# A change to a kernel

A Trainium2 kernel in raw Bass. Each change is traced through the code before it is run; then its result is given, and at the end why.

## The inputs

The reference program's inputs, by name, type and shape:

~~~text
x: float32 [32, 128, 128]
ctx_1024: float32 [32, 128, 128]
g_xattn: float32 [2]
g_ffn: float32 [2]
L0_xattn_w_sim: float32 [384]
L0_xattn_b_sim: float32 [1]
L0_xattn_W_qv: float32 [512, 128]
L0_xattn_b_qv: float32 [128]
L0_ffn_gate_weight: float32 [64, 128]
L0_ffn_e_bias: float32 [64]
L0_ffn_w1: float32 [64, 64, 128]
L0_ffn_w2: float32 [64, 128, 64]
L0_ffn_w3: float32 [64, 64, 128]
L0_ffn_shared_gate: float32 [128, 128]
L0_ffn_shared_up: float32 [128, 128]
L0_ffn_shared_down: float32 [128, 128]
L1_xattn_Wq: float32 [128, 128]
L1_xattn_bq: float32 [128]
L1_xattn_Wk: float32 [128, 128]
L1_xattn_bk: float32 [128]
L1_xattn_Wv: float32 [128, 128]
L1_xattn_bv: float32 [128]
L1_xattn_Wo: float32 [128, 128]
L1_xattn_bo: float32 [128]
L1_ffn_router_w: float32 [8, 128]
L1_ffn_router_bias: float32 [8]
L1_ffn_sw1: float32 [128, 256]
L1_ffn_sw3: float32 [128, 256]
L1_ffn_sw2: float32 [256, 128]
L1_ffn_ew1: float32 [8, 128, 128]
L1_ffn_ew2: float32 [8, 128, 128]
~~~

## The kernel

This version passes the check below. Parts that the changes do not touch are left out, as marked.

~~~python
from contextlib import ExitStack
import concourse.bass as bass
from concourse import mybir
F32 = mybir.dt.float32
BF16 = mybir.dt.bfloat16
I32 = mybir.dt.int32
ALU = mybir.AluOpType
ACT = mybir.ActivationFunctionType
AX = mybir.AxisListType
P = 128
NT = 32
QT = 4
NQ = NT // QT
E0 = 64
# ... lines 15 to 17 left out
NPAIR = E0 // 2
# ... lines 19 to 21 left out
EPS = 1e-5
# ... lines 23 to 27 left out
def at(t, n=P):
    return slice(t * n, (t + 1) * n) if isinstance(t, int) else bass.ds(t * n, n)
def after(eng, sem, t, per=1):
    if isinstance(t, int) and t < 0:
        return
    eng.wait_ge(sem, t * per + per)
def hold(eng, passed):
    eng.sem_inc(passed, 1)
def pipeline(eng, count, ring, stages):
    last = max(lag for lag, _ in stages)
    first = -(-(last + ring) // ring) * ring
    turns = (count - first) // ring
    def one(s):
        for lag, step in stages:
            t = s - lag
            if 0 <= t < count:
                step(t, t % ring, t // ring)
    for s in range(first):
        one(s)
    with eng.Fori(0, turns) as i:
        for v in range(ring):
            for lag, step in stages:
                c = first + v - lag
                step(i * ring + c, c % ring, i + c // ring)
    for s in range(first + turns * ring, count + last):
        one(s)
def build(nc, A, out, dbg=None):
    ctx = ExitStack()
    with ctx:
# ... lines 57 to 59 left out
        def sem(name):
            if name not in sems:
                sems[name] = ctx.enter_context(nc.semaphore(name))
            return sems[name]
        bank = [ctx.enter_context(nc.psum_tensor(f"bank{k}", [P, 512], F32)) for k in range(8)]
        rows_dram = nc.dram_tensor("token_rows", (NT * P, ROW), F32).ap()
        acc_dram = [nc.dram_tensor(f"expert_sums{j}", (NROWS, P), F32).ap() for j in range(2)]
        x_all = sb("x_all", NT * P)
        xT_all = sb("xT_all", NT * P)
        kT_all = sb("kT_all", NT * P)
        v_all = sb("v_all", NT * P)
# ... lines 71 to 96 left out
        bk = sb("bk", 1)
# ... lines 98 to 101 left out
        wT = sb("wT", 8 * P)
        GATE, SG, SU, SD, WQ, WK, WV, WO = range(8)
# ... lines 104 to 115 left out
        def carve(cols, dt=F32):
            words = cols if dt in (F32, I32) else (cols + 1) // 2
            a = arena[:, used[0]:used[0] + words]
            used[0] += words
            assert used[0] <= 26200, used[0]
            return a if dt == F32 else a.bitcast(dt)
        RA = 4
        ctx_in = [carve(P) for _ in range(RA)]
        xn = [carve(P) for _ in range(RA)]
        eT = [carve(P) for _ in range(RA)]
        cT = [carve(P) for _ in range(RA)]
        cw = [carve(P) for _ in range(RA)]
        st = [carve(6) for _ in range(RA)]
        mv = [carve(2) for _ in range(RA)]
        ve = [carve(1) for _ in range(RA)]
# ... lines 131 to 148 left out
        st1 = [carve(6) for _ in range(RA)]
        mv1 = [carve(2) for _ in range(RA)]
        ve1 = [carve(1) for _ in range(RA)]
        rstd1 = [carve(1) for _ in range(RA)]
        xn1 = [carve(P) for _ in range(RA)]
        xn1T = [carve(P) for _ in range(RA)]
        end_a = used[0]
        logits = carve(NT * E0)
# ... lines 157 to 186 left out
        slot_row = carve(E0)
        gidx = carve(E0, I32)
# ... lines 189 to 212 stand in the diff
        a1 = [carve(P) for _ in range(2)]
        x2 = [carve(P) for _ in range(2)]
        cst = [carve(6) for _ in range(2)]
        cmv = [carve(2) for _ in range(2)]
        cve = [carve(1) for _ in range(2)]
# ... lines 218 to 232 left out
        RD = 4
        dst = [carve(6) for _ in range(RD)]
        dmv = [carve(2) for _ in range(RD)]
        dve_ = [carve(1) for _ in range(RD)]
# ... lines 237 to 251 left out
        sleft = carve(NT * 14)
        fh = [carve(512) for _ in range(2)]
# ... lines 254 to 261 stand in the diff
        block = ctx.enter_context(nc.Block())
        IDENT_OK, ZEROS_OK, ROWV_OK, WCOL_OK, CONSTS_OK = 2, 5, 6, 8, 31
        BQV_OK, WQV_OK, BO_OK, WO_OK, SD_OK, HEAD_OK, SW_OK = 1, 2, 3, 4, 5, 6, 8
        @block.sync
        def _(sp):
            xd = A["x"].rearrange("t p d -> p t d")
            xv = x_all[:, :].rearrange("p (t d) -> p t d", d=P)
            sp.dma_start(xv[:, 0:8, :], xd[:, 0:8, :]).then_inc(sem("x_first"), 16)
            for name, o, n in (("L0_xattn_b_qv", BQV, 128), ("L0_ffn_e_bias", EB, 64), ("L1_xattn_bo", BO, 128),
                               ("L1_ffn_router_bias", RB, 8), ("L0_xattn_b_sim", BSIM, 1), ("g_xattn", GX, 2),
                               ("g_ffn", GF, 2)):
                sp.dma_start(rowin[0:1, o:o + n], A[name].rearrange("(a d) -> a d", a=1)).then_inc(sem("rows_in"), 16)
            sp.dma_start(wcol[:, :], A["L0_xattn_w_sim"].rearrange("(c p) -> p c", p=P),
                         allow_slow_non_contiguous=True).then_inc(sem("cols_in"), 16)
            for name, dst_ in (("L1_xattn_bq", bq), ("L1_xattn_bk", bk), ("L1_xattn_bv", bv)):
                sp.dma_start(dst_[:, :], A[name].rearrange("(p c) -> p c", c=1)).then_inc(sem("cols_in"), 16)
            sp.dma_start(wqv[:, :].rearrange("p (c n) -> p c n", c=4),
                         A["L0_xattn_W_qv"].rearrange("(c p) n -> p c n", p=P)).then_inc(sem("wqv_in"), 16)
            wn = wnat[:, :].rearrange("p (k d) -> p k d", d=P)
            sp.dma_start(wn[0:E0, GATE, :], A["L0_ffn_gate_weight"]).then_inc(sem("wnat_in"), 16)
            for name, k in (("L0_ffn_shared_gate", SG), ("L0_ffn_shared_up", SU), ("L0_ffn_shared_down", SD),
                            ("L1_xattn_Wq", WQ), ("L1_xattn_Wk", WK), ("L1_xattn_Wv", WV), ("L1_xattn_Wo", WO)):
                sp.dma_start(wn[:, k, :], A[name]).then_inc(sem("wnat_in"), 16)
            sp.dma_start(rw_nat[0:E1, :], A["L1_ffn_router_w"]).then_inc(sem("wnat_in"), 16)
            sp.dma_start(xv[:, 8:NT, :], xd[:, 8:NT, :]).then_inc(sem("x_rest"), 16)
            def ctx_tile(t, u, r):
                after(sp, sem("hqT_done"), t - RA)
                sp.dma_start(ctx_in[u], A["ctx_1024"][t:t + 1, :, :].rearrange("t p d -> p (t d)") if isinstance(t, int)
                             else A["ctx_1024"][bass.ds(t, 1), :, :].rearrange("t p d -> p (t d)")
                             ).then_inc(sem(f"ctx_in{u}"), 16)
# ... lines 292 to 298 stand in the diff
                for k in range(3):
                    sp.dma_start(av[:, k * 1408:(k + 1) * 1408], zeros[:, :]).then_inc(sem("acc_zero"), 16)
            sp.dma_start(sw1[:, :], A["L1_ffn_sw1"]).then_inc(sem("w_late"), 16)
            sp.dma_start(sw3[:, :], A["L1_ffn_sw3"]).then_inc(sem("w_late"), 16)
            sp.dma_start(sw2[:, :].rearrange("p (c n) -> p c n", c=2),
                         A["L1_ffn_sw2"].rearrange("(c p) n -> p c n", p=P)).then_inc(sem("w_late"), 16)
            sp.dma_start(ew1[:, :].rearrange("p (e n) -> p e n", e=E1),
# ... lines 306 to 320 stand in the diff
            def expert_weights(t, u, r):
                after(sp, sem("w2T_psum"), t - 2)
                for w, dst_ in (("L0_ffn_w1", w1n), ("L0_ffn_w3", w3n)):
                    src = A[w].rearrange("e f d -> (e f) d")
                    sp.dma_start(dst_[u], src[at(t), :]).then_inc(sem(f"w_in{u}"), 16)
                src = A["L0_ffn_w2"]
                e2 = src[2 * t:2 * t + 2] if isinstance(t, int) else src[bass.ds(t * 2, 2)]
                sp.dma_start(w2n[u].rearrange("p (e f) -> p e f", e=2),
                             e2.rearrange("e d f -> d e f")).then_inc(sem(f"w_in{u}"), 16)
            pipeline(sp, NPAIR, 2, [(0, expert_weights)])
            sp.wait_ge(sem("acc_done0"), 16 * NPAIR)
            sp.wait_ge(sem("acc_done1"), 16 * NPAIR)
# ... lines 333 to 338 left out
            with sp.Fori(0, NQ) as q:
                sp.wait_ge(sem("y_added"), 1 + ((q * E1 + E1) * QT))
# ... lines 341 to 343 left out
            sp.wait_ge(sem("out_done"), 16 * NQ)
            if dbg:
                for k, v in dbg.items():
                    sp.dma_start(v, {"x_all": x_all, "kT_all": kT_all, "v_all": v_all, "slot_tok": slot_tok, "cnt": cnt,
# ... lines 348 to 350 left out
        def _(pool):
            k = [0]
            def link(ins):
# ... lines 354 to 359 stand in the diff
            assert k[0] == IDENT_OK
# ... lines 361 to 367 left out
            pool.wait_ge(sem("cols_in"), 16 * 4)
# ... lines 369 to 404 left out
            def a_pow(t, u, r):
                after(pool, sem("ve_done"), t, 3)
                pool.tensor_tensor(rstd[u], ve[u], half_pow[:, 0:1], ALU.pow).then_inc(sem("rstd_done"), 1)
            def a_gmax(t, u, r):
                pool.wait_ge(sem("max_steps"), t * 3 + 2)
                hold(pool, sem("pool_passed"))
                pool.partition_all_reduce(gmax[u], msim[u], P, bass.bass_isa.ReduceOp.max).then_inc(sem("gmax_done"), 1)
            def a_bias(t, u, r):
                after(pool, sem("x1_done"), t - RA)
                if isinstance(t, int) and t == 0:
                    pool.wait_ge(sem("scaled"), BQV_OK)
                pool.tensor_tensor(xb[u], x_all[:, at(t)], bqv_row[:, :], ALU.add).then_inc(sem("xb_done"), 1)
            def a_pow1(t, u, r):
                after(pool, sem("ve1_done"), t, 3)
                pool.tensor_tensor(rstd1[u], ve1[u], half_pow[:, 0:1], ALU.pow).then_inc(sem("rstd1_done"), 1)
            def a_keep(t, u, r):
# ... lines 421 to 432 stand in the diff
                for j in range(QT):
                    c = q * (QT * E0) + j * E0
                    pool.wait_ge(sem("s_done"), q * QT + (j + 1))
                    pool.tensor_tensor(s_bf[:, bass.ds(c + E0, E0)], s_bf[:, bass.ds(c, E0)],
                                       m_bf[:, bass.ds(c, E0)], ALU.add).then_inc(sem("s_done"), 1)
            for s_ in ("acc_zero",):
                pool.wait_ge(sem(s_), 16 * 6)
            pool.wait_ge(sem("wr_out"), 16)
# ... lines 441 to 447 stand in the diff
                                            in_offset=bass.IndirectOffsetOnAxis(ap=gi[u][:, j:j + 1], axis=0)
                                            ).then_inc(sem(f"xe_in{u}"), 16)
            def scatter(t, u, r):
                after(pool, sem("ye_done"), t)
                for j in range(2):
                    after(pool, sem(f"acc_done{j}"), t - 1, 16)
                    hold(pool, sem("pool_passed"))
# ... lines 455 to 462 stand in the diff
                after(pool, sem("x2_done"), t - 2)
                pool.tensor_tensor(x2[u], a0[u], a1[u], ALU.add).then_inc(sem("x2a"), 1)
                after(pool, sem("x2a"), t)
                pool.tensor_tensor(x_all[:, at(t)], x2[u], x_all[:, at(t)], ALU.add).then_inc(sem("x2_done"), 1)
            def c_pow(t, u, r):
                after(pool, sem("cve_done"), t, 3)
                pool.tensor_tensor(crs[u], cve[u], half_pow[:, 0:1], ALU.pow).then_inc(sem("crs_done"), 1)
# ... lines 470 to 486 left out
                after(pool, sem("dve_done"), t, 3)
# ... lines 488 to 493 left out
        def _(pe):
            def T(dst_, src, n=P):
                return pe.transpose(dst_, src, ident[0:n, 0:n])
# ... lines 497 to 510 left out
            pe.wait_ge(sem("scaled"), BO_OK)
            pe.wait_ge(sem("scaled"), WQV_OK)
            def a_T(t, u, r):
# ... lines 514 to 519 left out
            def a_S(t, u, r):
# ... lines 521 to 526 left out
            def a_PT(t, u, r):
# ... lines 528 to 530 left out
            def a_HC(t, u, r):
# ... lines 532 to 536 left out
            def a_HQ(t, u, r):
                after(pe, sem("pT_done"), t)
                after(pe, sem("hq_done"), t - 1)
                pe.matmul(bank[3][:, 0:P], ctx_in[u], pT[u], start=True, stop=True).then_inc(sem("hqT_done"), 1)
            def a_OUT(t, u, r):
# ... lines 542 to 548 left out
                after(pe, sem("ehT_done"), t)
# ... lines 550 to 580 stand in the diff
            pe.wait_ge(sem("x1_done"), NT)
# ... lines 582 to 587 left out
            with pe.Fori(0, NQ) as q:
                pe.wait_ge(sem("s_done"), q * QT + (QT + 1))
                pe.wait_ge(sem("key_done"), 1 + (q))
# ... lines 591 to 601 left out
                m.then_inc(sem("lists_psum"), 1)
            pe.wait_ge(sem("s_done"), NT + 1)
            pe.wait_ge(sem("key_done"), 1 + (NQ))
            pe.matmul(bank[5][:, 0:E0], ones_bf[:, :], s_bf[:, NT * E0:(NT + 1) * E0], start=True, stop=True
                      ).then_inc(sem("cnt_psum"), 1)
# ... lines 607 to 634 stand in the diff
                after(pe, sem("w2T_done"), t - 1, 2)
                T(bank[1][:, 0:P], w2n[u]).then_inc(sem("w2T_psum"), 1)
            def b_X(t, u, r):
                after(pe, sem(f"xe_in{u}"), r, 32)
                after(pe, sem("xeT_done"), t - 1)
                T(bank[2][:, 0:P], xe[u][:, 0:P])
                T(bank[2][:, P:2 * P], xe[u][:, ROW:ROW + P]).then_inc(sem("xeT_psum"), 1)
            def b_H(t, u, r):
# ... lines 643 to 645 left out
                for j in range(2):
                    m = pe.matmul(bank[3][:, j * P:(j + 1) * P], xeT[u][:, j * P:(j + 1) * P],
                                  w13T[u][:, j * P:(j + 1) * P], start=True, stop=True)
                m.then_inc(sem("h_psum"), 1)
            def b_HT(t, u, r):
                after(pe, sem("hh_done"), t)
                after(pe, sem("hhT_done"), t - 1)
                T(bank[4][:, 0:P], hh[u]).then_inc(sem("hhT_psum"), 1)
            def b_Y(t, u, r):
                after(pe, sem("hhT_done"), t)
# ... lines 656 to 662 stand in the diff
                after(pe, sem("cxn_done"), t)
                after(pe, sem("cxT_done"), t - 1)
                T(bank[0][:, 0:P], cxn[u]).then_inc(sem("cxT_psum"), 1)
            def c_Q(t, u, r):
                after(pe, sem("cxT_done"), t)
                after(pe, sem("qm_done"), t - 1)
                pe.matmul(bank[1][:, 0:P], wT[:, WQ * P:(WQ + 1) * P], cxT[u], start=True, stop=True
# ... lines 670 to 709 left out
            pe.wait_ge(sem("scaled"), WO_OK)
# ... lines 711 to 733 left out
            pe.wait_ge(sem("scaled"), SW_OK)
            with pe.Fori(0, NQ) as q:
                xq = xT_all[:, bass.ds(q * 512, 512)]
                for c in range(2):
                    pe.wait_ge(sem("fh_done"), 1 + (q * 2 + c))
# ... lines 739 to 741 left out
                pe.wait_ge(sem("fh_done"), 1 + (q * 2 + 2))
                pe.wait_ge(sem("fx_done"), 1 + (q))
# ... lines 744 to 747 left out
                m.then_inc(sem("fy_psum"), 1)
            pe.wait_ge(sem("fx_done"), 1 + (NQ))
            with pe.Fori(0, NQ) as q:
                xq = xT_all[:, bass.ds(q * 512, 512)]
                def up(e):
                    if e >= 0:
                        pe.wait_ge(sem("eh_done"), 1 + (q * E1 + (e - 1) if e >= 1 else q * E1))
# ... lines 755 to 757 left out
                    pe.wait_ge(sem("eh_done"), 1 + (q * E1 + (e + 1)))
                    if e >= 1:
                        pe.wait_ge(sem("y_added"), 1 + ((q * E1 + (e - 1)) * QT))
                    else:
                        pe.wait_ge(sem("y_added"), 1 + (q * (E1 * QT)))
# ... lines 763 to 765 left out
                    m.then_inc(sem("ey_psum"), 1)
# ... lines 767 to 772 left out
        def _(act):
# ... lines 774 to 778 left out
            act.activation(wT[:, 0:E0], bank[0][:, 0:E0], ACT.Copy).then_inc(sem("wT_done"), 1)
            act.activation(wT[:, P:4 * P], bank[0][:, P:4 * P], ACT.Copy).then_inc(sem("wT_done"), 1)
            act.activation(wT[:, 4 * P:8 * P], bank[1][:, :], ACT.Copy).then_inc(sem("wT_done"), 1)
            act.activation(rwT[:, 0:E1], bank[2][:, 0:E1], ACT.Copy).then_inc(sem("wT_done"), 1)
# ... lines 783 to 788 stand in the diff
                after(act, sem("max_steps"), t, 3)
                after(act, sem("prn_done"), t - RA)
                act.activation(pr[u], bank[1][:, 0:P], ACT.Exp, bias=nb[u], accum_out=ssum[u]
                               ).then_inc(sem("pr_done"), 1)
            def a_eb(t, u, r):
                after(act, sem("ngmax_done"), t)
                after(act, sem("hc_psum"), t - RA)
                act.activation(eb[u], msim[u].broadcast_to([P, P]), ACT.Exp, bias=ngmax[u]).then_inc(sem("eb_done"), 1)
            def a_prn(t, u, r):
                after(act, sem("rs_done"), t)
                after(act, sem("pT_psum"), t - RA)
                act.activation(prn[u], pr[u], ACT.Copy, scale=rs[u]).then_inc(sem("prn_done"), 1)
            def a_pT(t, u, r):
                after(act, sem("pT_psum"), t)
                after(act, sem("hqT_done"), t - RA)
                act.activation(pT[u], bank[2][:, 0:P], ACT.Copy).then_inc(sem("pT_done"), 1)
            def a_hq(t, u, r):
                after(act, sem("hqT_done"), t)
                after(act, sem("out_psum"), t - RA)
                act.activation(hq[u], bank[3][:, 0:P], ACT.Copy).then_inc(sem("hq_done"), 1)
            def a_x1T(t, u, r):
                after(act, sem("xn1T_psum"), t)
                after(act, sem("lg_psum"), t - RA)
                after(act, sem("xT_kept"), t - RA)
# ... lines 813 to 844 stand in the diff
                act.activation(w13T[u].rearrange("p (e k f) -> p k e f", e=2, k=2),
                               bank[0][:, 0:2 * P].rearrange("p (k e f) -> p k e f", k=2, e=2), ACT.Copy
                               ).then_inc(sem("w13T_done"), 1)
            def b_xeT(t, u, r):
                after(act, sem("xeT_psum"), t)
                after(act, sem("h_psum"), t - 2)
                act.activation(xeT[u], bank[2][:, 0:2 * P], ACT.Copy).then_inc(sem("xeT_done"), 1)
            def b_silu(t, u, r):
                after(act, sem("h_psum"), t)
                after(act, sem("hh_done"), t - 2)
                act.activation(sil[u].rearrange("p (e f) -> p e f", e=2),
                               bank[3][:, 0:2 * P].rearrange("p (e k f) -> p e k f", e=2, k=2)[:, :, 0, :], ACT.Silu
                               ).then_inc(sem("sil_done"), 1)
            def b_hhT(t, u, r):
# ... lines 859 to 865 stand in the diff
                act.activation(cxT[u], bank[0][:, 0:P], ACT.Copy).then_inc(sem("cxT_done"), 1)
# ... lines 867 to 870 left out
            def c_ppT(t, u, g):
                act.wait_ge(sem("ppT_psum"), t * 4 + (g + 1))
                after(act, sem("pv_psum"), t - 2)
                act.activation(ppT[u][:, g * 512:(g + 1) * 512], bank[4 + g % 2][:, :], ACT.Copy
# ... lines 875 to 895 left out
                    act.wait_ge(sem("fh_done"), 1 + (q * 2 + c))
# ... lines 897 to 900 left out
                    act.wait_ge(sem("ey_psum"), 1 + (q * E1 + (e - 1) if e >= 1 else q * E1))
                    act.activation(eh[e % 2], bank[5 + e % 2][:, :], ACT.Gelu).then_inc(sem("eh_done"), 1)
        @block.vector
        def _(dve):
# ... lines 905 to 913 left out
            dve.tensor_scalar(bqv_row[:, :], rowv[:, BQV:BQV + P], th[:, 0:1], None, ALU.mult
                              ).then_inc(sem("scaled"), 1)
            dve.wait_ge(sem("wqv_in"), 16)
            dve.tensor_scalar(wqv[:, :], wqv[:, :], th[:, 0:1], None, ALU.mult).then_inc(sem("scaled"), 1)
            dve.wait_ge(sem("bvo_psum"), 1)
            link(dve.tensor_tensor(bo_row[:, :], bank[3][:, 0:P], rowv[:, BO:BO + P], ALU.add))
            dve.tensor_scalar(bo_row[:, :], bo_row[:, :], th[:, 1:2], None, ALU.mult).then_inc(sem("scaled"), 1)
            dve.tensor_scalar(wT[:, WO * P:(WO + 1) * P], wT[:, WO * P:(WO + 1) * P], th[:, 1:2], None, ALU.mult
                              ).then_inc(sem("scaled"), 1)
            dve.tensor_scalar(wT[:, SD * P:(SD + 1) * P], wT[:, SD * P:(SD + 1) * P], th[:, 2:3], None, ALU.mult
                              ).then_inc(sem("scaled"), 1)
            dve.wait_ge(sem("pool_setup"), CONSTS_OK)
            link(dve.tensor_scalar(imod8[:, :], imod8[:, :], 7, None, ALU.bitwise_and))
# ... lines 927 to 944 stand in the diff
                dve.tensor_scalar(xn[u], x_all[:, at(t)], mv[u][:, 0:1], rstd[u], ALU.subtract, ALU.mult
                                  ).then_inc(sem("xn_done"), 1)
            def a_cw(t, u, r):
                dve.wait_ge(sem("eT_done"), t * 2 + 1)
                after(dve, sem("sim_psum"), t - RA)
                dve.tensor_scalar(cw[u], cT[u], wcol[:, 2:3], wcol[:, 0:1], ALU.mult, ALU.add
                                  ).then_inc(sem("cw_done"), 1)
# ... lines 952 to 959 stand in the diff
            def a_rs(t, u, r):
                after(dve, sem("pr_done"), t)
                dve.reciprocal(rs[u], ssum[u]).then_inc(sem("rs_done"), 1)
# ... lines 963 to 973 stand in the diff
            def a_eh(t, u, r):
                after(dve, sem("hq_done"), t)
                dve.tensor_tensor(ehT[u], eT[u], hq[u], ALU.mult).then_inc(sem("ehT_done"), 1)
            def a_x1(t, u, r):
# ... lines 978 to 993 stand in the diff
            link(dve.tensor_tensor(v3(sfc, E0), v3(sc, E0), eb_b, ALU.add))
# ... lines 995 to 1029 left out
                hold(dve, sem("dve_passed"))
# ... lines 1031 to 1034 left out
                hold(dve, sem("dve_passed"))
# ... lines 1036 to 1043 left out
                hold(dve, sem("dve_passed"))
# ... lines 1045 to 1047 left out
                hold(dve, sem("dve_passed"))
# ... lines 1049 to 1075 left out
                                         ).then_inc(sem("key_done"), 1)
                dve.wait_ge(sem("key_done"), 1 + (q + 1))
# ... lines 1078 to 1081 left out
                dve.wait_ge(sem("lists_psum"), 1 + (q))
# ... lines 1083 to 1100 left out
            dve.wait_ge(sem("lists_psum"), 1 + (NQ))
# ... lines 1102 to 1115 left out
            link(dve.tensor_reduce(slot_tok[:, :].rearrange("p (g e) -> p g e", g=8),
                                   tbl[0][:, :].rearrange("p (g b e) -> p g e b", g=8, b=8), AX.X, ALU.add))
# ... lines 1118 to 1121 left out
            link(dve.tensor_scalar(slot_row[:, :], slot_tok[:, :], dump_row[:, 0:1], None, ALU.subtract))
            link(dve.tensor_tensor(slot_row[:, :], slot_row[:, :], filled[:, :], ALU.mult))
# ... lines 1124 to 1138 stand in the diff
                after(dve, sem("w2T_psum"), t)
                after(dve, sem("y_psum"), t - 2)
                dve.tensor_copy(w2T[u][0:F0, 0:P], bank[1][0:F0, 0:P]).then_inc(sem("w2T_done"), 1)
                dve.tensor_copy(w2T[u][F0:P, P:2 * P], bank[1][F0:P, 0:P]).then_inc(sem("w2T_done"), 1)
            def b_hh(t, u, r):
                after(dve, sem("sil_done"), t)
                after(dve, sem("hhT_psum"), t - 2)
                dve.tensor_tensor(hh[u].rearrange("p (e f) -> p e f", e=2),
                                  bank[3][:, 0:2 * P].rearrange("p (e k f) -> p e k f", e=2, k=2)[:, :, 1, :],
                                  sil[u].rearrange("p (e f) -> p e f", e=2), ALU.mult).then_inc(sem("hh_done"), 1)
            def b_gi(t, u, r):
                after(dve, sem(f"xe_in{u}"), r - 1, 32)
                dve.tensor_copy(gi[u], gidx[:, at(t, 2)]).then_inc(sem("gi_done"), 1)
# ... lines 1152 to 1158 stand in the diff
                    col = j * ROW + P + e
                    w = xe[u][:, col:col + 1] if isinstance(t, int) else xe[u][:, bass.ds(col, 1)]
# ... lines 1161 to 1171 stand in the diff
                dve.tensor_scalar(cxn[u], x_all[:, at(t)], cmv[u][:, 0:1], crs[u], ALU.subtract, ALU.mult
                                  ).then_inc(sem("cxn_done"), 1)
            def c_qm(t, u, r):
                after(dve, sem("q_psum"), t)
                after(dve, sem("s_psum"), t - 2, 4)
                dve.scalar_tensor_tensor(
# ... lines 1178 to 1180 left out
                    op0=ALU.add, op1=ALU.mult).then_inc(sem("qm_done"), 1)
            def c_max(t, u, g):
                dve.wait_ge(sem("s_psum"), t * 4 + (g + 1))
                dve.tensor_reduce(smax[u][:, g * 4:g * 4 + 4], bank[2 + g % 2][:, :].rearrange("p (h k) -> p h k", h=4),
                                  AX.X, ALU.max).then_inc(sem("smax_done"), 1)
# ... lines 1186 to 1199 left out
            def c_x3(t, u, r):
                after(dve, sem("c_out_psum"), t)
# ... lines 1202 to 1208 stand in the diff
            ])
# ... lines 1210 to 1225 stand in the diff
            dve.wait_ge(sem("dsc_done"), 1)
            link(dve.tensor_tensor(selv[:, :, 0:8], v3(dsc, E1),
                                   rowv[:, RB:RB + E1].rearrange("p (a e) -> p a e", a=1).broadcast_to([P, NT, E1]),
                                   ALU.add))
# ... lines 1230 to 1248 left out
            with dve.Fori(0, NQ) as q:
                for c in range(2):
                    dve.wait_ge(sem("fg_done"), q * 2 + (c + 1))
                    dve.wait_ge(sem("fy_psum"), 1 + (q))
                    dve.tensor_tensor(fh[c], bank[3][:, :], fg[c], ALU.mult).then_inc(sem("fh_done"), 1)
                dve.wait_ge(sem("fy_psum"), 1 + (q + 1))
                xq = x_all[:, bass.ds(q * 512, 512)]
                dve.tensor_tensor(xq, bank[4][:, :], xq, ALU.add).then_inc(sem("fx_done"), 1)
            dve.wait_ge(sem("fx_done"), 1 + (NQ))
            with dve.Fori(0, NQ) as q:
                for e in range(E1):
                    dve.wait_ge(sem("ey_psum"), 1 + (q * E1 + (e + 1)))
                    dve.wait_ge(sem("y_added"), 1 + ((q * E1 + e) * QT))
# ... lines 1262 to 1265 left out
                                                 op0=ALU.mult, op1=ALU.add).then_inc(sem("y_added"), 1)
# ... lines 1267 to 1286 left out
~~~

## The check

Each version is built for the chip and then run in the instruction-level simulator with its race detector on. The run must end, and the outputs must be finite and agree with the reference within bounds. A version can fail by a data race, a semaphore race, a deadlock, NaN or inf, wrong values, a read of memory that it has not written, or a refusal by the build. The simulator fills memory that was never written with NaN and refuses most reads of bytes that still belong to an earlier tile. The race detector takes semaphore waits and drains, with what follows from them, as order. Queue order serves between TensorE's matmuls and transposes, except in the row-tile case below; on another engine it does not order a compute instruction's write after an earlier compute instruction's read, whatever the distance. It also counts as data races, when nothing orders them, two engines on one PSUM bank and 32-partition quadrant, reads included; two matmuls from different row tiles of one tiling mode into one bank and quadrant; and two Pool instructions in which different Q7 cores both read or both write the same 16 partitions, the cores being counted from each operand's start partition. A wait on an engine's compute instruction covers its earlier compute instructions. Most reads of SBUF or PSUM bytes last written under another tensor's name are refused, padding included.

## Change 1, to the kernel above

~~~diff
--- before.py
+++ after.py
@@ -189,24 +189,21 @@
         sidx = carve(E0, I32)
         end_r = used[0]
         used[0] = 0
-        RB_ = 2
-        w1n = [carve(P) for _ in range(RB_)]
-        w3n = [carve(P) for _ in range(RB_)]
-        w2n = [carve(P) for _ in range(RB_)]
-        w13T = [carve(2 * P) for _ in range(RB_)]
-        w2T = [carve(2 * P) for _ in range(RB_)]
+        RB_ = 4
+        w1n = [carve(P) for _ in range(2)] * 2
+        w3n = [carve(P) for _ in range(2)] * 2
+        w2n = [carve(P) for _ in range(2)] * 2
+        w13T = [carve(2 * P) for _ in range(2)] * 2
+        w2T = [carve(2 * P) for _ in range(2)] * 2
         xe = [carve(2 * ROW) for _ in range(RB_)]
-        xeT = [carve(2 * P) for _ in range(RB_)]
-        sil = [carve(P) for _ in range(RB_)]
-        hh = [carve(P) for _ in range(RB_)]
-        hhT = [carve(P) for _ in range(RB_)]
+        xeT = [carve(2 * P) for _ in range(2)] * 2
+        sil = [carve(P) for _ in range(2)] * 2
+        hh = [carve(P) for _ in range(2)] * 2
+        hhT = [carve(P) for _ in range(2)] * 2
         ye = [carve(2 * P) for _ in range(RB_)]
         gi = [carve(2, I32) for _ in range(RB_)]
         si = [carve(2, I32) for _ in range(RB_)]
-        kv_in = [carve(P) for _ in range(2)]
-        kv_T = [carve(P) for _ in range(2)]
-        sh_s = [carve(512) for _ in range(2)]
-        sh_h = [carve(512) for _ in range(2)]
+        sh_s, sh_u, sh_h, sh_y = (carve(512) for _ in range(4))
         assert used[0] <= end_a
         used[0] = end_a
         a0 = [carve(P) for _ in range(2)]
@@ -254,8 +251,8 @@
         fg = [carve(512) for _ in range(2)]
         eh = [carve(512) for _ in range(2)]
         assert used[0] <= end_a
-        FREE_AT_START = dict(pe=("lists_psum", "ey_psum", "fy_psum"), act=("eh_done",),
-                             dve=("key_done", "shh_done", "shx_done", "fh_done", "fx_done", "y_added"))
+        FREE_AT_START = dict(pe=("lists_psum", "ey_psum", "fy_psum"), act=("eh_done", "shu_done", "shy_done"),
+                             pool=("shh_done", "shx_done"), dve=("key_done", "fh_done", "fx_done", "y_added"))
         def start(eng, name):
             for n in FREE_AT_START[name]:
                 eng.sem_inc(sem(n), 1)
@@ -292,7 +289,7 @@
             def rows_out(t, u, r):
                 after(sp, sem("xn1_done"), t)
                 sp.dma_start(rows_dram[at(t), 0:P], xn1[u]).then_inc(sem(f"rows_out{u}"), 16)
-            pipeline(sp, NT, RA, [(0, ctx_tile), (3, rows_out)])
+            pipeline(sp, NT, RA, [(0, ctx_tile), (4, rows_out)])
             sp.wait_ge(sem("pool_setup"), ZEROS_OK)
             for acc in acc_dram:
                 av = acc.rearrange("(p r) d -> p (r d)", p=P)
@@ -306,15 +303,9 @@
                          A["L1_ffn_ew1"].rearrange("e p n -> p e n")).then_inc(sem("w_late"), 16)
             sp.dma_start(ew2[:, :].rearrange("p (e n) -> p e n", e=E1),
                          A["L1_ffn_ew2"].rearrange("e p n -> p e n")).then_inc(sem("w_late"), 16)
-            def kv_tile(t, u, r):
-                after(sp, sem("kvT"), t - 2)
-                sp.dma_start(kv_in[u], A["ctx_1024"][t:t + 1, :, :].rearrange("t p d -> p (t d)") if isinstance(t, int)
-                             else A["ctx_1024"][bass.ds(t, 1), :, :].rearrange("t p d -> p (t d)")
-                             ).then_inc(sem(f"ctx_in{u}"), 16)
             sp.wait_ge(sem("lg_done"), NT)
             for u in range(RA):
                 sp.wait_ge(sem(f"rows_out{u}"), 16 * (NT // RA))
-            pipeline(sp, NT, 2, [(0, kv_tile)])
             sp.wait_ge(sem("wr_done"), 1)
             sp.dma_start(rows_dram[:, P:ROW].rearrange("(t p) e -> p t e", p=P),
                          wr.rearrange("p (t e) -> p t e", e=E0)).then_inc(sem("wr_out"), 16)
@@ -354,6 +345,7 @@
                 k[0] += 1
                 ins.then_inc(sem("pool_setup"), 1)
                 pool.wait_ge(sem("pool_setup"), k[0])
+            start(pool, "pool")
             link(pool.memset(ident[:, :], 0.0))
             link(pool.affine_select(out=ident[:, :], in_=ident[:, :], compare_op=ALU.not_equal, fill=1.0, base=0,
                                pattern=[[-1, P]], channel_multiplier=1))
@@ -421,12 +413,20 @@
                 after(pool, sem("xn1T_done"), t)
                 pool.tensor_copy(xT_all[:, at(t)], xn1T[u]).then_inc(sem("xT_kept"), 1)
             pool.wait_ge(sem("x_rest"), 16)
-            pipeline(pool, NT, RA, [(0, a_pow), (1, a_gmax), (2, a_pow1), (1, a_bias), (3, a_keep)])
+            pipeline(pool, NT, RA, [(2, a_gmax), (4, a_pow1), (3, a_bias), (5, a_keep), (0, a_pow)])
+            for u in range(RA):
+                pool.wait_ge(sem(f"rows_out{u}"), 16 * (NT // RA))
             pool.wait_ge(sem("lg_done"), NT)
             pool.wait_ge(sem("xn1T_psum"), NT)
             pool.wait_ge(sem("out_psum"), NT)
             for u in range(2):
                 pool.memset(w2T[u], 0.0).then_inc(sem("w2T_zero"), 1)
+            with pool.Fori(0, NQ) as q:
+                pool.wait_ge(sem("shu_done"), 1 + (q + 1))
+                pool.tensor_tensor(sh_h, sh_s, sh_u, ALU.mult).then_inc(sem("shh_done"), 1)
+                pool.wait_ge(sem("shy_done"), 1 + (q + 1))
+                xq = x_all[:, bass.ds(q * 512, 512)]
+                pool.tensor_tensor(xq, xq, sh_y, ALU.add).then_inc(sem("shx_done"), 1)
             pool.memset(s_bf[:, 0:E0], 0.0).then_inc(sem("s_done"), 1)
             with pool.Fori(0, NQ) as q:
                 pool.wait_ge(sem("m_done"), q + 1)
@@ -441,7 +441,7 @@
             pool.wait_ge(sem("idx_done"), 2)
             def gather(t, u, r):
                 after(pool, sem("gi_done"), t)
-                after(pool, sem("ye_done"), t - 2)
+                after(pool, sem("ye_done"), t - RB_)
                 for j in range(2):
                     hold(pool, sem("pool_passed"))
                     pool.indirect_dma_start(out=xe[u][:, j * ROW:(j + 1) * ROW], out_offset=None, in_=rows_dram,
@@ -455,8 +455,7 @@
                     pool.indirect_dma_start(out=acc_dram[j], out_offset=bass.IndirectOffsetOnAxis(ap=si[u][:, j:j + 1], axis=0),
                                             in_=ye[u][:, j * P:(j + 1) * P], in_offset=None, compute_op=ALU.add,
                                             bounds_check=NROWS - 1, oob_is_err=True).then_inc(sem(f"acc_done{j}"), 16)
-            pipeline(pool, NPAIR, 2, [(2, scatter), (0, gather)])
-            pool.wait_ge(sem("k_done"), NT)
+            pipeline(pool, NPAIR, RB_, [(3, scatter), (0, gather)])
             pool.wait_ge(sem("v_done"), NT)
             def c_sum(t, u, r):
                 after(pool, sem(f"sums_in{u}"), r, 32)
@@ -550,31 +549,37 @@
                 pe.matmul(b, ehT[u], wqv[:, 2 * P:3 * P], start=False, stop=True).then_inc(sem("out_psum"), 1)
             def a_XT(t, u, r):
                 after(pe, sem("xn1_done"), t)
-                after(pe, sem("xn1T_done"), t - 1)
+                after(pe, sem("lg_done"), t - 1)
                 T(bank[6][:, 0:P], xn1[u]).then_inc(sem("xn1T_psum"), 1)
             def a_LG(t, u, r):
                 after(pe, sem("xn1T_done"), t)
-                after(pe, sem("lg_done"), t - 1)
-                pe.matmul(bank[7][:, 0:P], xn1T[u], wT[:, GATE * P:(GATE + 1) * P], start=True, stop=True
+                pe.matmul(bank[6][:, P:2 * P], xn1T[u], wT[:, GATE * P:(GATE + 1) * P], start=True, stop=True
                           ).then_inc(sem("lg_psum"), 1)
-            pipeline(pe, NT, RA, [(0, a_T), (2, a_OUT), (1, a_PT), (1, a_HC), (3, a_XT), (0, a_S), (1, a_HQ),
-                                  (3, a_LG)])
+            def a_KV(t, u, r):
+                after(pe, sem("v_done"), t - 1)
+                b = bank[7]
+                pe.matmul(b[:, 0:P], wT[:, WK * P:(WK + 1) * P], cT[u], start=True, stop=True)
+                pe.matmul(b[:, P:2 * P], cT[u], wT[:, WV * P:(WV + 1) * P], start=True, stop=True
+                          ).then_inc(sem("kv_psum"), 1)
+            pipeline(pe, NT, RA, [(2, a_S), (4, a_OUT), (3, a_PT), (1, a_T), (5, a_XT), (3, a_HC), (3, a_HQ),
+                                  (2, a_KV), (5, a_LG)])
+            pe.wait_ge(sem("xT_kept"), NT)
             pe.wait_ge(sem("eT_done"), 2 * NT)
             pe.wait_ge(sem("pr_done"), NT)
             pe.wait_ge(sem("pT_done"), NT)
-            def kv_T_(t, u, r):
-                pe.wait_ge(sem(f"ctx_in{u}"), 16 * (NT // RA) + r * 16 + 16)
-                after(pe, sem("kvT_done"), t - 1)
-                T(bank[0][:, 0:P], kv_in[u]).then_inc(sem("kvT"), 1)
-            def kv_K(t, u, r):
-                after(pe, sem("kvT_done"), t)
-                after(pe, sem("k_done"), t - 1)
-                pe.matmul(bank[1][:, 0:P], wT[:, WK * P:(WK + 1) * P], kv_T[u], start=True, stop=True
-                          ).then_inc(sem("k_psum"), 1)
-                after(pe, sem("v_done"), t - 1)
-                pe.matmul(bank[2][:, 0:P], kv_T[u], wT[:, WV * P:(WV + 1) * P], start=True, stop=True
-                          ).then_inc(sem("v_psum"), 1)
-            pipeline(pe, NT, 2, [(0, kv_T_), (1, kv_K)])
+            pe.wait_ge(sem("scaled"), SD_OK)
+            with pe.Fori(0, NQ) as q:
+                xq = xT_all[:, bass.ds(q * 512, 512)]
+                pe.wait_ge(sem("shu_done"), 1 + q)
+                pe.matmul(bank[0][:, :], wT[:, SG * P:(SG + 1) * P], xq, start=True, stop=True)
+                pe.matmul(bank[1][:, :], wT[:, SU * P:(SU + 1) * P], xq, start=True, stop=True
+                          ).then_inc(sem("sh_psum"), 1)
+                pe.wait_ge(sem("shh_done"), 1 + (q + 1))
+                pe.wait_ge(sem("shy_done"), 1 + q)
+                for j in range(QT):
+                    m = pe.matmul(bank[2][:, j * P:(j + 1) * P], sh_h[:, j * P:(j + 1) * P],
+                                  wT[:, SD * P:(SD + 1) * P], start=True, stop=True)
+                m.then_inc(sem("shy_psum"), 1)
             pe.wait_ge(sem("pool_setup"), CONSTS_OK)
             pe.wait_ge(sem("lg_done"), NT)
             pe.wait_ge(sem("xn1T_done"), NT)
@@ -607,28 +612,10 @@
             pe.wait_ge(sem("tbl_done"), 1)
             pe.wait_ge(sem("hq_done"), NT)
             pe.matmul(bank[3][:, :], same8[:, :], tbl[2][:, :], start=True, stop=True).then_inc(sem("slot_psum"), 1)
-            pe.wait_ge(sem("xT_kept"), NT)
-            pe.wait_ge(sem("k_done"), NT)
-            pe.wait_ge(sem("v_done"), NT)
-            pe.wait_ge(sem("kvT_done"), NT)
-            with pe.Fori(0, NQ // 2) as i:
-                for u in range(2):
-                    q = i * 2 + u
-                    xq = xT_all[:, bass.ds(q * 512, 512)]
-                    pe.wait_ge(sem("shh_done"), 1 + (q))
-                    pe.matmul(bank[0][:, :], wT[:, SG * P:(SG + 1) * P], xq, start=True, stop=True)
-                    pe.matmul(bank[1][:, :], wT[:, SU * P:(SU + 1) * P], xq, start=True, stop=True
-                              ).then_inc(sem("sh_psum"), 1)
-                    pe.wait_ge(sem("shh_done"), 1 + (q + 1))
-                    pe.wait_ge(sem("shx_done"), 1 + (q))
-                    for j in range(QT):
-                        m = pe.matmul(bank[2][:, j * P:(j + 1) * P], sh_h[u][:, j * P:(j + 1) * P],
-                                      wT[:, SD * P:(SD + 1) * P], start=True, stop=True)
-                    m.then_inc(sem("shy_psum"), 1)
-            pe.wait_ge(sem("shx_done"), 1 + (NQ))
+            pe.wait_ge(sem("shy_done"), 1 + NQ)
             pe.wait_ge(sem("slot_done"), 1)
             def b_W(t, u, r):
-                after(pe, sem(f"w_in{u}"), r, 48)
+                after(pe, sem(f"w_in{u % 2}"), r * 2 + u // 2, 48)
                 after(pe, sem("w13T_done"), t - 1)
                 T(bank[0][:, 0:P], w1n[u])
                 T(bank[0][:, P:2 * P], w3n[u]).then_inc(sem("w13T_psum"), 1)
@@ -656,7 +643,7 @@
                 after(pe, sem("w2T_done"), t, 2)
                 after(pe, sem("ye_done"), t - 1)
                 pe.matmul(bank[5][:, 0:2 * P], hhT[u], w2T[u], start=True, stop=True).then_inc(sem("y_psum"), 1)
-            pipeline(pe, NPAIR, 2, [(0, b_W), (0, b_X), (0, b_H), (1, b_HT), (1, b_Y)])
+            pipeline(pe, NPAIR, RB_, [(0, b_W), (1, b_X), (2, b_HT), (1, b_H), (2, b_Y)])
             pe.wait_ge(sem("ye_done"), NPAIR)
             pe.wait_ge(sem("w2T_done"), 2 * NPAIR)
             def c_XT(t, u, r):
@@ -783,6 +770,7 @@
             def a_E(t, u, r):
                 after(act, sem("T_psum"), t)
                 after(act, sem("out_psum"), t - RA)
+                after(act, sem("kv_psum"), t - RA)
                 act.activation(cT[u], bank[0][:, P:2 * P], ACT.Copy).then_inc(sem("eT_done"), 1)
                 act.activation(eT[u], bank[0][:, 0:P], ACT.Copy).then_inc(sem("eT_done"), 1)
             def a_exp(t, u, r):
@@ -813,32 +801,26 @@
                 act.activation(xn1T[u], bank[6][:, 0:P], ACT.Copy).then_inc(sem("xn1T_done"), 1)
             def a_lg(t, u, r):
                 after(act, sem("lg_psum"), t)
-                act.activation(logits[:, at(t, E0)], bank[7][:, 0:E0], ACT.Copy).then_inc(sem("lg_done"), 1)
-            pipeline(act, NT, RA, [(1, a_eb), (0, a_E), (1, a_pT), (3, a_x1T), (0, a_exp), (1, a_hq), (0, a_prn),
-                                   (3, a_lg)])
+                act.activation(logits[:, at(t, E0)], bank[6][:, P:P + E0], ACT.Copy).then_inc(sem("lg_done"), 1)
+            def a_kv(t, u, r):
+                after(act, sem("kv_psum"), t)
+                act.activation(kT_all[:, at(t)], bank[7][:, 0:P], ACT.Identity, bias=bk[:, 0:1])
+                act.activation(v_all[:, at(t)], bank[7][:, P:2 * P], ACT.Copy).then_inc(sem("v_done"), 1)
+            act.wait_ge(sem("cols_in"), 16 * 4)
+            pipeline(act, NT, RA, [(3, a_eb), (2, a_exp), (3, a_pT), (1, a_E), (5, a_x1T), (3, a_hq), (2, a_prn),
+                                   (2, a_kv), (5, a_lg)])
             act.wait_ge(sem("lg_done"), NT)
             act.activation(sc, logits, ACT.Sigmoid).then_inc(sem("sc_done"), 1)
-            act.wait_ge(sem("lg_psum"), NT)
-            act.wait_ge(sem("xT_kept"), NT)
-            act.wait_ge(sem("out_psum"), NT)
-            def kv_t(t, u, r):
-                after(act, sem("kvT"), t)
-                after(act, sem("v_psum"), t - 2)
-                act.activation(kv_T[u], bank[0][:, 0:P], ACT.Copy).then_inc(sem("kvT_done"), 1)
-            def kv_e(t, u, r):
-                after(act, sem("k_psum"), t)
-                act.activation(kT_all[:, at(t)], bank[1][:, 0:P], ACT.Identity, bias=bk[:, 0:1]
-                               ).then_inc(sem("k_done"), 1)
-                after(act, sem("v_psum"), t)
-                act.activation(v_all[:, at(t)], bank[2][:, 0:P], ACT.Copy).then_inc(sem("v_done"), 1)
-            act.wait_ge(sem("cols_in"), 16 * 4)
-            pipeline(act, NT, 2, [(0, kv_t), (1, kv_e)])
-            with act.Fori(0, NQ // 2) as i:
-                for u in range(2):
-                    q = i * 2 + u
-                    act.wait_ge(sem("sh_psum"), q + 1)
-                    act.wait_ge(sem("shh_done"), 1 + (q))
-                    act.activation(sh_s[u], bank[0][:, :], ACT.Silu).then_inc(sem("shs_done"), 1)
+            for u in range(RA):
+                act.wait_ge(sem(f"rows_out{u}"), 16 * (NT // RA))
+            with act.Fori(0, NQ) as q:
+                act.wait_ge(sem("sh_psum"), q + 1)
+                act.wait_ge(sem("shh_done"), 1 + q)
+                act.activation(sh_s, bank[0][:, :], ACT.Silu)
+                act.activation(sh_u, bank[1][:, :], ACT.Copy).then_inc(sem("shu_done"), 1)
+                act.wait_ge(sem("shy_psum"), q + 1)
+                act.wait_ge(sem("shx_done"), 1 + q)
+                act.activation(sh_y, bank[2][:, :], ACT.Copy).then_inc(sem("shy_done"), 1)
             def b_w13(t, u, r):
                 after(act, sem("w13T_psum"), t)
                 after(act, sem("h_psum"), t - 2)
@@ -859,7 +841,7 @@
                 after(act, sem("hhT_psum"), t)
                 after(act, sem("y_psum"), t - 2)
                 act.activation(hhT[u], bank[4][:, 0:P], ACT.Copy).then_inc(sem("hhT_done"), 1)
-            pipeline(act, NPAIR, 2, [(0, b_w13), (0, b_xeT), (0, b_silu), (1, b_hhT)])
+            pipeline(act, NPAIR, RB_, [(0, b_w13), (1, b_xeT), (2, b_hhT), (1, b_silu)])
             def c_xT(t, u, r):
                 after(act, sem("cxT_psum"), t)
                 after(act, sem("q_psum"), t - 2)
@@ -927,18 +909,24 @@
             link(dve.tensor_scalar(mod8[:, :], imod8[:, :], 0, None, ALU.is_equal))
             link(dve.tensor_scalar(ihead[:, :], ihead[:, :], 3, 3, ALU.logical_shift_right, ALU.bitwise_and))
             dve.tensor_scalar(head_m[:, :], ihead[:, :], 0, None, ALU.is_equal).then_inc(sem("scaled"), 1)
-            def norm_stats(src, s_, m_, v_, stats, t):
-                hold(dve, sem("dve_passed"))
-                dve.bn_stats(s_, src).then_inc(stats, 1)
-                dve.wait_ge(stats, t * 3 + 1)
-                hold(dve, sem("dve_passed"))
-                dve.bn_aggr(m_, s_).then_inc(stats, 1)
-                dve.wait_ge(stats, t * 3 + 2)
-                dve.tensor_scalar(v_, m_[:, 1:2], EPS, None, ALU.add).then_inc(stats, 1)
-            def a_stats(t, u, r):
+            def norm_steps(src, s_, m_, v_, stats, first=None):
+                def sums(t, u, r):
+                    if first:
+                        first(t, u, r)
+                    hold(dve, sem("dve_passed"))
+                    dve.bn_stats(s_[u], src[:, at(t)]).then_inc(sem(stats), 1)
+                def moments(t, u, r):
+                    dve.wait_ge(sem(stats), t * 3 + 1)
+                    hold(dve, sem("dve_passed"))
+                    dve.bn_aggr(m_[u], s_[u]).then_inc(sem(stats), 1)
+                def variance(t, u, r):
+                    dve.wait_ge(sem(stats), t * 3 + 2)
+                    dve.tensor_scalar(v_[u], m_[u][:, 1:2], EPS, None, ALU.add).then_inc(sem(stats), 1)
+                return sums, moments, variance
+            def x_there(t, u, r):
                 if isinstance(t, int) and t in (0, 8):
                     dve.wait_ge(sem("x_first" if t == 0 else "x_rest"), 16)
-                norm_stats(x_all[:, at(t)], st[u], mv[u], ve[u], sem("ve_done"), t)
+            a_sums, a_moments, a_var = norm_steps(x_all, st, mv, ve, "ve_done", x_there)
             def a_xn(t, u, r):
                 after(dve, sem("rstd_done"), t)
                 after(dve, sem("hc_psum"), t - RA)
@@ -952,8 +940,10 @@
             def a_max(t, u, r):
                 after(dve, sem("sim_psum"), t)
                 dve.tensor_reduce(mraw[u], bank[1][:, 0:P], AX.X, ALU.max).then_inc(sem("max_steps"), 1)
+            def a_msim(t, u, r):
                 dve.wait_ge(sem("max_steps"), t * 3 + 1)
                 dve.tensor_scalar(msim[u], mraw[u], rowv[:, BSIM:BSIM + 1], None, ALU.add).then_inc(sem("max_steps"), 1)
+            def a_nb(t, u, r):
                 dve.wait_ge(sem("max_steps"), t * 3 + 2)
                 dve.tensor_scalar(nb[u], msim[u], -1.0, rowv[:, BSIM:BSIM + 1], ALU.mult, ALU.add
                                   ).then_inc(sem("max_steps"), 1)
@@ -963,11 +953,13 @@
             def a_ng(t, u, r):
                 after(dve, sem("gmax_done"), t)
                 dve.tensor_scalar(ngmax[u], gmax[u], -1.0, None, ALU.mult).then_inc(sem("ngmax_done"), 1)
-            def a_hc(t, u, r):
+            def a_hcr(t, u, r):
                 after(dve, sem("hc_psum"), t)
                 dve.reciprocal(hcr[u], bank[4][:, P:P + 1]).then_inc(sem("hc_steps"), 1)
+            def a_hc(t, u, r):
                 dve.wait_ge(sem("hc_steps"), t * 3 + 1)
                 dve.tensor_scalar(hc[u], bank[4][:, 0:1], hcr[u], None, ALU.mult).then_inc(sem("hc_steps"), 1)
+            def a_ec(t, u, r):
                 dve.wait_ge(sem("hc_steps"), t * 3 + 2)
                 after(dve, sem("out_psum"), t - RA)
                 dve.tensor_scalar(ecT[u], eT[u], hc[u], None, ALU.mult).then_inc(sem("hc_steps"), 1)
@@ -978,16 +970,19 @@
                 after(dve, sem("out_psum"), t)
                 after(dve, sem("xb_done"), t)
                 dve.tensor_tensor(x_all[:, at(t)], bank[5][:, 0:P], xb[u], ALU.add).then_inc(sem("x1_done"), 1)
+            def x1_there(t, u, r):
                 after(dve, sem("x1_done"), t)
-                norm_stats(x_all[:, at(t)], st1[u], mv1[u], ve1[u], sem("ve1_done"), t)
+            b_sums, b_moments, b_var = norm_steps(x_all, st1, mv1, ve1, "ve1_done", x1_there)
             def a_xn1(t, u, r):
                 after(dve, sem("rstd1_done"), t)
                 after(dve, sem("xn1T_psum"), t - RA)
                 after(dve, sem(f"rows_out{u}"), r - 1, 16)
                 dve.tensor_scalar(xn1[u], x_all[:, at(t)], mv1[u][:, 0:1], rstd1[u], ALU.subtract, ALU.mult
                                   ).then_inc(sem("xn1_done"), 1)
-            pipeline(dve, NT, RA, [(0, a_stats), (1, a_ng), (0, a_xn), (2, a_x1), (1, a_hc), (0, a_cw), (2, a_xn1),
-                                   (0, a_max), (0, a_rs), (1, a_eh)])
+            pipeline(dve, NT, RA, [
+                (3, a_ng), (1, a_xn), (2, a_max), (4, a_x1), (2, a_msim), (4, b_sums), (2, a_nb), (4, b_moments),
+                (1, a_cw), (4, b_var), (0, a_sums), (3, a_hcr), (2, a_rs), (0, a_moments), (3, a_hc), (4, a_xn1),
+                (0, a_var), (3, a_ec), (3, a_eh)])
             dve.wait_ge(sem("sc_done"), 1)
             v3 = lambda b, n: b.rearrange("p (t e) -> p t e", e=n)
             eb_b = rowv[:, EB:EB + E0].rearrange("p (a e) -> p a e", a=1).broadcast_to([P, NT, E0])
@@ -1124,15 +1119,6 @@
             link(dve.tensor_scalar(slot_row[:, :], slot_row[:, :], dump_row[:, 0:1], None, ALU.add))
             dve.tensor_copy(sidx[:, :], slot_row[:, :]).then_inc(sem("idx_done"), 1)
             dve.tensor_copy(rsum[:, 1:2], cnt[:, 0:1]).then_inc(sem("slot_done"), 1)
-            dve.wait_ge(sem("scaled"), SD_OK)
-            with dve.Fori(0, NQ // 2) as i:
-                for u in range(2):
-                    q = i * 2 + u
-                    dve.wait_ge(sem("shs_done"), q + 1)
-                    dve.tensor_tensor(sh_h[u], bank[1][:, :], sh_s[u], ALU.mult).then_inc(sem("shh_done"), 1)
-                    dve.wait_ge(sem("shy_psum"), q + 1)
-                    xq = x_all[:, bass.ds(q * 512, 512)]
-                    dve.tensor_tensor(xq, bank[2][:, :], xq, ALU.add).then_inc(sem("shx_done"), 1)
             def b_w2(t, u, r):
                 if isinstance(t, int) and t < 2:
                     dve.wait_ge(sem("w2T_zero"), 2)
@@ -1152,7 +1138,7 @@
             def b_y(t, u, r):
                 after(dve, sem("y_psum"), t)
                 for j in range(2):
-                    after(dve, sem(f"acc_done{j}"), t - 2, 16)
+                    after(dve, sem(f"acc_done{j}"), t - RB_, 16)
                 dve.tensor_copy(si[u], sidx[:, at(t, 2)])
                 for j in range(2):
                     e = 2 * t + j if isinstance(t, int) else t * 2 + j
@@ -1161,11 +1147,11 @@
                     m = dve.tensor_scalar(ye[u][:, j * P:(j + 1) * P], bank[5][:, j * P:(j + 1) * P], w, None, ALU.mult)
                 m.then_inc(sem("ye_done"), 1)
             dve.wait_ge(sem("idx_done"), 2)
-            pipeline(dve, NPAIR, 2, [(0, b_gi), (1, b_w2), (2, b_y), (1, b_hh)])
+            pipeline(dve, NPAIR, RB_, [(0, b_gi), (0, b_w2), (1, b_hh), (2, b_y)])
             dve.wait_ge(sem("scaled"), HEAD_OK)
-            def c_stats(t, u, r):
+            def x2_there(t, u, r):
                 after(dve, sem("x2_done"), t)
-                norm_stats(x_all[:, at(t)], cst[u], cmv[u], cve[u], sem("cve_done"), t)
+            c_sums, c_moments, c_var = norm_steps(x_all, cst, cmv, cve, "cve_done", x2_there)
             def c_xn(t, u, r):
                 after(dve, sem("crs_done"), t)
                 after(dve, sem("cxT_psum"), t - 2)
@@ -1202,7 +1188,8 @@
                 after(dve, sem("x2b_done"), t)
                 dve.tensor_tensor(x_all[:, at(t)], bank[7][:, 0:P], x2b[u], ALU.add).then_inc(sem("x3_done"), 1)
             pipeline(dve, NT, 2, [
-                (1, lambda t, u, r: c_max(t, u, 0)), (1, lambda t, u, r: c_max(t, u, 1)), (0, c_stats),
+                (1, lambda t, u, r: c_max(t, u, 0)), (1, lambda t, u, r: c_max(t, u, 1)),
+                (0, c_sums), (0, c_moments), (0, c_var),
                 (1, lambda t, u, r: c_dif(t, u, 0)), (1, lambda t, u, r: c_dif(t, u, 1)), (0, c_xn),
                 (1, lambda t, u, r: c_max(t, u, 2)), (2, c_o), (1, lambda t, u, r: c_dif(t, u, 2)), (2, c_o2),
                 (1, lambda t, u, r: c_max(t, u, 3)), (0, c_qm), (1, lambda t, u, r: c_dif(t, u, 3)), (2, c_x3),
@@ -1210,16 +1197,16 @@
             dve.wait_ge(sem("w_late"), 16 * 5)
             dve.tensor_scalar(sw2[:, :], sw2[:, :], th[:, 3:4], None, ALU.mult).then_inc(sem("scaled"), 1)
             dve.tensor_scalar(ew2[:, :], ew2[:, :], th[:, 3:4], None, ALU.mult).then_inc(sem("scaled"), 1)
-            def d_stats(t, u, r):
+            def x3_there(t, u, r):
                 if isinstance(t, int) and t == 0:
                     dve.wait_ge(sem("x3_done"), NT)
-                norm_stats(x_all[:, at(t)], dst[u], dmv[u], dve_[u], sem("dve_done"), t)
+            d_sums, d_moments, d_var = norm_steps(x_all, dst, dmv, dve_, "dve_done", x3_there)
             def d_xn(t, u, r):
                 after(dve, sem("drs_done"), t)
                 after(dve, sem("dxT_psum"), t - RD)
                 dve.tensor_scalar(dxn[u], x_all[:, at(t)], dmv[u][:, 0:1], drs[u], ALU.subtract, ALU.mult
                                   ).then_inc(sem("dxn_done"), 1)
-            pipeline(dve, NT, RD, [(0, d_stats), (1, d_xn)])
+            pipeline(dve, NT, RD, [(0, d_sums), (2, d_xn), (0, d_moments), (1, d_var)])
             selv, s8v_, s8xv, slv = v3(selx, 14), v3(s8, 8), v3(s8x, 8), v3(sleft, 14)
             link(dve.memset(selx, BIG))
             link(dve.memset(s8x, BIG))
~~~

### Trace

**Step 1. The diff, hunk by hunk.**
- Arena: RB_ becomes 4. xe, ye, gi and si get 4 slots; the others are two-slot lists doubled. kv_in and kv_T go; sh_s, sh_u, sh_h, sh_y are single.
- FREE_AT_START: shu_done and shy_done for ACT, shh_done and shx_done for Pool.
- SP: rows_out lag 3 to 4; the kv_tile pipeline goes.
- Pool: start call, new phase A lags, rows_out waits, shared-expert loop, gather and scatter with ring 4, k_done wait gone.
- PE: logits move to bank 6, a_KV uses bank 7, shared loop moves earlier (banks 0, 1, 2), b_W count and phase B lags change.
- ACT: a_kv, cols_in wait moved, shared loop, new orders.
- DVE: norm_stats becomes norm_steps (sums, moments, variance); a_max and a_hc split; shared loop removed; pipelines of all four phases reordered.

**Step 2. Space.** `assert used[0] <= end_a`. ROW = P + E0 = 192, from `rows_dram[:, P:ROW]` filled with e=E0. New words: w1n, w3n, w2n 768; w13T, w2T 1024; xe 1536; xeT 512; sil, hh, hhT 768; ye 1024; gi, si 16; sh 2048. The sum is 7696 words, 30784 bytes. In phase A the printed carves give 2560 + 36 + 40 + 1024 = 3660. Lines 131 to 148 are left out, but the names used imply eight P-wide rings (pr, prn, pT, eb, hq, ecT, ehT, xb; 4096) and ten one-word rings (40), about 7796 words or 31184 bytes. That leaves about 400 bytes; the exact total is unprinted, and nothing shows an overrun.

**Step 3. Phase A, is there a cycle?** Take trip s.
- PE starts with a_S(s-2), which needs cw of DVE trip s-1. a_T(s-1) needs a_xn(s-1), second in DVE's trip, whose rstd comes from Pool's previous trip.
- DVE runs a_ng(s-3) on gmax from Pool trip s-1; then a_max, a_x1, a_nb need PE's first two stages, and a_x1 also xb_done from Pool trip s-1. ACT's a_exp(s-2) needs a_nb; a_pT and a_E follow; PE's a_HC needs a_eb, ACT's first; a_HQ needs a_pT.
- DVE's a_hcr waits on a_HC, a_rs on a_exp. a_xn1(s-4) waits on a_pow1(s-4), second on Pool, which needs b_var, earlier on DVE. a_eh waits on a_hq, placed after a_x1T(s-5), for which xn1 is from the trip before.

No stage waits on a later stage of its own engine among the printed waits. Counts: ve_done has all three steps at lag 0, ve1_done at lag 4, max_steps at lag 2, hc_steps at lag 3. Each counter gets a tile's three increments before the next tile's, so `t * 3 + 1` and `t * 3 + 2` fit.

**Step 4. Banks 6 and 7.** a_XT(t) waits lg_done t-1; a_LG writes bank 6 after xn1T_done(t); a_lg reads after lg_psum. Bank 6 therefore alternates. a_KV waits v_done t-1, and that increment sits on the second ACT read, covering the first. cT[u] is rewritten after `after(act, sem("kv_psum"), t - RA)`. Both banks are ordered.

**Step 5. Slot reuse on DVE.** mv[u] is rewritten by a_moments(t) after a_xn(t-4) read it. Is that write ordered after the read? a_cw(t-4) waits eT_done, which follows T_psum and so xn_done(t-4). mv1[u]: a_x1(t) waits out_psum(t), which PE issues after a_XT(t-4), which waited xn1_done(t-4). Those waits close both.

**Step 6. Shared-expert loop.** At q=0 PE needs shu_done 1, which start gives. ACT waits sh_psum 1 and shh_done 1, then raises shu_done to 2; Pool waits 2 and raises shh_done to 2; PE waits 2 and shy_done 1. ACT then waits shy_psum 1 and shx_done 1. At q=7 the same holds with 8 and 9. sh_h is rewritten only after ACT's second half of the earlier trip, which waited shy_psum. All Pool operands are SBUF, as the Trainium skill's PSUM page demands of GpSimd. Bytes of xn1 and xn1T: rows_out waits on ACT and Pool, and PE's `xT_kept` wait ahead of sh_psum, protect them. The last shx write is covered on Pool by its later wait on the s_bf memset's s_done. PE lost k_done and v_done, but its `lg_done >= NT` wait follows all a_kv on ACT.

**Step 7. Phase B.** w_in count: t = 4r + u, t//2 = 2r + u//2, which matches `r * 2 + u // 2`; at t=31, r=7, u=3 gives 15, so 768 = 16*48. Trip s: PE W(s) needs w2T_done(s-1); DVE b_w2(s) needs y_psum(s-2), PE's last stage, which needs ye_done(s-3) and hhT(s-2), whose hh came in DVE's trip s-1. Scatter(s-3) on Pool precedes gather(s) and needs ye(s-3) from DVE trip s-1. gi, xe, si and ye are guarded at t-4. No cycle appears.

**Step 8. Phase C.** c_sums, c_moments and c_var stand at lag 0, adjacent. Counts go 3t+1, 3t+2, 3t+3, as before.

**Step 9. Phase D.** The list is `[(0, d_sums), (2, d_xn), (0, d_moments), (1, d_var)]`. Here d_var lags one trip behind. Do absolute counts still fit? By hand on dve_done:
- s=0: d_sums(0) gives 1. d_moments(0) waits 0*3+1 = 1, passes, gives 2. d_var(-1) is skipped.
- s=1: d_sums(1) gives 3. d_xn(-1) is skipped. d_moments(1) executes `dve.wait_ge(sem(stats), t * 3 + 1)`, that is 4. Only three increments have been issued.
- The fourth would be the `bn_aggr` of `d_moments(1)` itself, and d_var(0) is the next stage of the same trip on the same engine; both are behind this wait.

Could another engine raise dve_done? The printed users are norm_steps on DVE and Pool's `after(pool, sem("dve_done"), t, 3)`, a wait. FREE_AT_START does not name dve_done. Nothing supplies the fourth increment, so DVE stops for good. Pool's first wait for 3 passes, since d_sums(1) already made 3; that would let it read ve[0] before d_var(0) wrote it.

**Step 10. What that early pass means.** dve_done reaching 3 by d_sums(1) lets Pool compute pow on dve_[0] with no write of it ordered. It could surface as a race or an unwritten read, since dve_[0] was not written under that name. Yet s=1 lies in the prologue, unrolled, and the blocked DVE wait is independent of Pool. The blockage holds on every schedule.

**Step 11. Weighing.** Phases A, B, C and the shared loop hold up on the printed lines. Phase D contains a self-wait in its second trip: DVE waits for 4 with 3 increments and its own next instruction owing the fourth. The forecast is a deadlock. The second possibility is a report on Pool's early read of dve_[0].

Verdict before the run: it deadlocks (chance of passing: 2 in 100).

### Result

The version deadlocked.

~~~text
DeadlockException: Deadlock detected!
simulate(): machine quiescent with 26 timeline(s) still parked — deadlock:
  core 0 I-1238: parked on SemWait { wait: SyncWait { sync_type: semaphore, id: 170, ant_name: Some("dve_done"), wait_mode: sem_ge_imm, wait_value: Some(6), wait_reg: None }, receive_overhead_ns: 35 }
  core 0 I-2948: parked on SemWait { wait: SyncWait { sync_type: semaphore, id: 226, ant_name: Some("dxn_done"), wait_mode: sem_ge_imm, wait_value: Some(1), wait_reg: None }, receive_overhead_ns: 29 }
[cut]
~~~

## Trying a fix

Step 9 found this fault. The printed wait for `dve_done` 6 is Pool's tile 1, 1 * 3 + 3; `dxn_done` 1 lacks any `d_xn`. DVE's own wait for 4 is likely in the cut part. The entry `(1, d_var)` is the fault; the variance must precede the next tile's sums.

~~~diff
--- before.py
+++ after.py
@@ -1207,5 +1207,5 @@
                 dve.tensor_scalar(dxn[u], x_all[:, at(t)], dmv[u][:, 0:1], drs[u], ALU.subtract, ALU.mult
                                   ).then_inc(sem("dxn_done"), 1)
-            pipeline(dve, NT, RD, [(0, d_sums), (2, d_xn), (0, d_moments), (1, d_var)])
+            pipeline(dve, NT, RD, [(0, d_sums), (2, d_xn), (0, d_moments), (0, d_var)])
             selv, s8v_, s8xv, slv = v3(selx, 14), v3(s8, 8), v3(s8x, 8), v3(sleft, 14)
             link(dve.memset(selx, BIG))
~~~

With all three steps at lag 0, tile t leaves the count at 3t + 3, so DVE's waits and Pool's wait fit. The wait in `d_moments(t)` for `d_sums(t)` covers the earlier `d_xn(t-4)`, which read `dmv[u]` and had itself waited for Pool's read of `dve_[u]`. The prologue stays at 8 trips. The remaining risk is a later fault in the unprinted PE or ACT parts of phase D, which looks small. Chance of passing: 88 in 100.

The patched version passed the check.

The run confirms that giving `d_var` lag 0 ends the deadlock; it was not run on a chip. This cures the fault, since the third count of a tile is now its variance. It gives up only the trip of distance between `d_moments` and `d_var`; `d_xn` keeps lag 2. The other `norm_steps` users have equal lags, so nothing printed there needs mending. The reordered hunks were run only together. The forecast's remark on unprinted PE and ACT parts was a guess.

## Why change 1 failed

The rule comes from the code. `moments` and `variance` wait for `t * 3 + 1` and `t * 3 + 2`, and Pool waits for all three counts of a tile, so the increments have to come tile by tile. Before the change `norm_stats` ran the three steps inside one stage, and no lag could come between them.

A chip would hang too (not run): the Trainium skill's page on debugging hangs lists unsatisfiable semaphore waits as a cause.

The trace in hindsight. The forecast was right, by the true cause, and step 9 decided it. Step 9 has one slip of name: what Pool could read early in phase D is `dve_[0]`, as step 10 writes, and not `ve[0]`, which belongs to phase A. Step 1 errs in one small point: the diff splits phase C's `c_stats` in place and does not reorder that pipeline. Recounted: 7696 and 7796 words, 15 and 768 for `w_in`, and 8 and 9 in the shared loop hold.

Step 10's early pass is supported by Pool's parked wait: Pool had passed 3. The run reported no fault on the read that follows. Step 10's ground that `dve_[0]` "was not written under that name" is weak, because `carve` returns slices of one `arena`. In the patched version 3 is reached only by `d_var(0)`.

The pass also settles for the checker what rested on left-out parts: the space in step 2 (eight and ten rings inferred), the waits in step 3 and the `xn_done` link in step 5.

To carry over. When one function is split into pipeline stages that share a counter with absolute waits such as `t * 3 + 1`, count the semaphore, for every pipeline that uses it, until the stage with the largest lag has run for two tiles. Stages with different lags can interleave the tiles' increments, and a wait can then stand ahead of the increment it needs or pass on another tile's.
